# A change to a kernel

A Trainium2 kernel in Tile for eight cores. Each change is traced through the code before it is run; then its result is given, and at the end why.

## The inputs

From the reference program:

~~~python
kernel_name = 'mk_adj_resnorm_d2_adj_r2_6dec98'
~~~

The reference program's inputs, by name, type and shape, before any split over the cores:

~~~text
x: bfloat16 [32, 256, 384]
adj: bfloat16 [32, 256, 256]
L0_gnn_W_left: bfloat16 [2, 384, 384]
L0_gnn_W_right: bfloat16 [2, 384, 384]
L0_gnn_W_lin: bfloat16 [2, 384, 384]
L0_gnn_b_lin: bfloat16 [2, 384]
L0_gnn_ln_a: bfloat16 [2, 384]
L0_gnn_ln_b: bfloat16 [2, 384]
L1_gnn_Wl: bfloat16 [2, 384, 384]
L1_gnn_bl: bfloat16 [2, 384]
L1_gnn_Ws: bfloat16 [2, 384, 384]
L1_gnn_bs: bfloat16 [2, 384]
L1_gnn_Wr: bfloat16 [2, 384, 384]
L1_gnn_br: bfloat16 [2, 384]
L1_gnn_ln_w: bfloat16 [2, 384]
L1_gnn_ln_b: bfloat16 [2, 384]
~~~

## The kernel

This version passes the check below.

~~~python
import math
import concourse.tile as tile
from concourse import bass, mybir
from concourse.libnrt import PhysicalAddress, get_dma_mask_from_physical, logical_to_physical_core_id
P = 128
S = 256
D = 384
NB = 4
OFFSET = 2
MANUAL = lambda ET: {ET.PE, ET.DVE, ET.Activation, ET.Pool}
BF = mybir.dt.bfloat16
F32 = mybir.dt.float32
ALU = mybir.AluOpType
ACT = mybir.ActivationFunctionType
AX = mybir.AxisListType
TEMPER = float(math.sqrt(D))
def input_shard_spec():
    eight = ("core_a", "core_b", "hbm")
    spec = {"x": (eight, None, None), "adj": (eight, None, None)}
    for nm in "lsr":
        spec[f"L1_gnn_W{nm}"] = (None, eight, None)
    return spec
def kernel(tc: tile.TileContext, ins: dict, outs: list) -> None:
    nc = tc.nc
    ET = mybir.EngineType
    out = outs[0]
    from contextlib import ExitStack
    with ExitStack() as es:
        const = es.enter_context(tc.tile_pool(name="const", bufs=1))
        stage = es.enter_context(tc.tile_pool(name="stage", bufs=2))
        work = es.enter_context(tc.tile_pool(name="work", bufs=3))
        small = es.enter_context(tc.tile_pool(name="small", bufs=8))
        psum = es.enter_context(tc.tile_pool(name="psum", bufs=8, space=bass.MemoryType.PSUM))
        def bank(shape, dt=F32):
            return psum.tile(shape, dt, tag="bank", name="bank")
        xs = [const.tile([P, 2, D], BF, name=f"x{b}") for b in range(NB)]
        adjs = [const.tile([P, 2, S], BF, name=f"adj{b}") for b in range(NB)]
        W, bc, bias3 = {}, {}, []
        def load_x(b):
            nc.sync.dma_start(out=xs[b][:], in_=ins["x"][b].rearrange("(i p) d -> p i d", p=P))
        def load_adj(b):
            nc.sync.dma_start(out=adjs[b][:], in_=ins["adj"][b].rearrange("(i p) d -> p i d", p=P))
        def load_w(name, l):
            if "left" in name or "right" in name:
                t = const.tile([P, 3, D], BF, name=f"{name}{l}")
            else:
                t = stage.tile([P, 3, D], BF, name="wstage")
            nc.sync.dma_start(out=t[:], in_=ins[name][l].rearrange("(c p) h -> p c h", p=P))
            W[name, l] = t
        def load_bc(name, l):
            t = const.tile([P, D], BF, name=f"bc_{name}{l}")
            nc.sync.dma_start(out=t[:], in_=ins[name][l].partition_broadcast(P))
            bc[name, l] = t
        load_x(0)
        load_w("L0_gnn_W_left", 0)
        load_w("L0_gnn_W_right", 0)
        load_adj(0)
        load_w("L0_gnn_W_lin", 0)
        load_bc("L0_gnn_b_lin", 0)
        load_x(1)
        load_adj(1)
        load_x(2)
        load_adj(2)
        load_x(3)
        load_adj(3)
        rows = const.tile([12, P], BF, name="rows")
        for k, nm in enumerate(("L0_gnn_ln_a", "L0_gnn_ln_b", "L1_gnn_ln_w", "L1_gnn_ln_b")):
            nc.sync.dma_start(out=rows[3 * k:3 * k + 3, :], in_=ins[nm][0].rearrange("(c p) -> c p", p=P))
        wsh = const.tile([96, 3, D], BF, name="wsh")
        for k, nm in enumerate("lrs"):
            nc.sync.dma_start(out=wsh[:, k, :], in_=ins[f"L1_gnn_W{nm}"][:].rearrange("l o h -> (l o) h"))
        load_w("L0_gnn_W_lin", 1)
        load_w("L0_gnn_W_left", 1)
        load_w("L0_gnn_W_right", 1)
        load_bc("L0_gnn_b_lin", 1)
        load_bc("L0_gnn_ln_a", 1)
        load_bc("L0_gnn_ln_b", 1)
        for l in range(2):
            t = const.tile([P, 3, D], BF, name=f"bias3{l}")
            for k, nm in enumerate("lrs"):
                nc.sync.dma_start(out=t[:, k, :], in_=ins[f"L1_gnn_b{nm}"][l].partition_broadcast(P))
            bias3.append(t)
        load_bc("L1_gnn_ln_w", 1)
        load_bc("L1_gnn_ln_b", 1)
        ones = const.tile([P, P], BF, name="ones")
        nc.vector.memset(ones[:], 1.0)
        ident = const.tile([P, P], BF, name="ident")
        nc.gpsimd.affine_select(out=ident[:], in_=ones[:], compare_op=ALU.is_equal, fill=0.0, base=0,
                                pattern=[[-1, P]], channel_multiplier=1)
        powc = const.tile([P, 4], F32, name="powc")
        nc.vector.memset(powc[:, 0:2], 0.5)
        nc.vector.memset(powc[:, 2:4], -0.5)
        hv = []
        for b in range(NB):
            t = const.tile([P, 2, 3, D + 2], BF, name=f"hv{b}")
            nc.gpsimd.memset(t[:, :, :, D:D + 2], 1.0)
            hv.append(t)
        wall = const.tile([P, 8, 864], BF, name="wall")
        everys = [const.tile([P, 7, 2 * D], BF, name=f"every{b}") for b in range(NB)]
        cols = const.tile([P, 12], F32, name="cols")
        A0, A1, AT = [None] * NB, [None] * NB, [None] * NB
        WT = {}
        def load_cols():
            pc = bank([P, 12], BF)
            nc.tensor.transpose(pc[:], rows[:], ident[0:12, 0:12])
            nc.vector.tensor_copy(cols[:], pc[:])
        def transpose_w(name, l):
            src = W[name, l]
            t = const.tile([P, 3, D], BF, name=f"T{name}{l}")
            for hc in range(3):
                ps = bank([P, 3, P], BF)
                for oc in range(3):
                    nc.tensor.transpose(ps[:, oc, :], src[:, oc, hc * P:(hc + 1) * P], ident[:])
                dst = t[:, hc, :].rearrange("p (o q) -> p o q", o=3)
                if hc == 1:
                    nc.scalar.copy(dst, ps[:])
                else:
                    nc.vector.tensor_copy(dst, ps[:])
            WT[name, l] = [t[:, hc, :] for hc in range(3)]
        def gather_w(cc):
            mine = const.tile([P, 3, 3, 96], BF, name="wmine")
            ps = bank([P, 3, 3, 96], BF)
            for k in range(3):
                for hc in range(3):
                    nc.tensor.transpose(ps[:, hc, k, :], wsh[:, k, hc * P:(hc + 1) * P], ident[0:96, 0:96])
            nc.scalar.copy(mine[:], ps[:])
            inc = cc.remote_dma_broadcast_einops(wall[:], mine[:].rearrange("p a b c -> p (a b c)"), remote_sem=cc.sems[NB],
                                                 repeat="R p f -> S p R f")
            cc.wait_inc(cc.sems[NB], inc, acquire=[wall[:]])
            for k, nm in enumerate("lrs"):
                for l in range(2):
                    WT[f"L1_gnn_W{nm}", l] = [wall[:, :, hc * 288 + k * 96 + l * 48:hc * 288 + k * 96 + l * 48 + 48] for hc in range(3)]
        def tri(out_ap, in_ap, cmp, sg):
            nc.gpsimd.affine_select(out=out_ap, in_=in_ap, compare_op=cmp, fill=0.0, base=0,
                                    pattern=[[0, 2], [-sg, P]], channel_multiplier=sg)
        def prep_adj(b):
            ps = bank([P, 4, P], BF)
            for J in range(2):
                for I in range(2):
                    nc.tensor.transpose(ps[:, 2 * J + I, :], adjs[b][:, I, J * P:(J + 1) * P], ident[:])
            at = const.tile([P, 4, P], BF, name=f"AT{b}")
            nc.vector.tensor_copy(at[:], ps[:])
            AT[b] = at
            A0[b] = const.tile([P, 6, P], BF, name=f"A0{b}")
            A1[b] = const.tile([P, 3, 2, P], BF, name=f"A1{b}")
        def prep_masks0(b):
            a0, at = A0[b], AT[b]
            dT = at[:, 0:4:3, :]
            dN = adjs[b][:].rearrange("p i (j q) -> p (i j) q", q=P)[:, 0:4:3, :]
            tri(a0[:, 0:5:4, :], dT, ALU.is_ge, 1)
            tri(a0[:, 1:6:4, :], dN, ALU.is_gt, -1)
            nc.gpsimd.tensor_copy(a0[:, 2, :], adjs[b][:, 0, P:S])
            nc.gpsimd.tensor_copy(a0[:, 3, :], at[:, 2, :])
        def prep_masks1(b):
            a1, dT = A1[b], AT[b][:, 0:4:3, :]
            tri(a1[:, 0], dT, ALU.is_gt, 1)
            tri(a1[:, 1], dT, ALU.is_gt, -1)
            tri(a1[:, 2], dT, ALU.is_equal, 1)
        def transpose_rows(b, src, scale=None, bias=None):
            hT = work.tile([P, 3, S], BF, name=f"hT{b}", bufs=2)
            ps = bank([P, 3, 2, P], BF)
            for c in range(3):
                for I in range(2):
                    nc.tensor.transpose(ps[:, c, I, :], src[:, I, c * P:(c + 1) * P], ident[:])
            pv = ps[:].rearrange("p c i q -> p c (i q)")
            if scale is None:
                nc.scalar.copy(hT[:], pv)
            else:
                for c in range(3):
                    nc.scalar.activation(hT[:, c, :], pv[:, c, :], ACT.Relu, scale=scale[:, c:c + 1], bias=bias[:, c:c + 1])
            return hT
        def project(hT, I, wt, dst, bias=None):
            ps = bank([P, D])
            for c in range(3):
                nc.tensor.matmul(ps[:], lhsT=hT[:, c, I * P:(I + 1) * P], rhs=wt[c], start=c == 0, stop=c == 2)
            if bias is None:
                nc.scalar.copy(dst, ps[:])
            else:
                nc.vector.tensor_tensor(dst, ps[:], bias, ALU.add)
        def row_stats(srcs):
            st = small.tile([P, 2, 6], F32, name="st")
            mv = small.tile([P, 2, 2], F32, name="mv")
            for I in range(2):
                nc.vector.bn_stats(st[:, I, :], srcs[I])
            for I in range(2):
                nc.vector.bn_aggr(mv[:, I, :], st[:, I, :])
            return mv
        def pow_(dst, src, k):
            nc.gpsimd.tensor_tensor(dst, src, powc[:, 2 * k:2 * k + 2], ALU.pow)
        def neg_shift(mv, r):
            nb = small.tile([P, 2], F32, name="nb")
            nc.vector.scalar_tensor_tensor(nb[:], mv[:, :, 0], -1.0, r[:], ALU.mult, ALU.mult)
            return nb
        def normalise(srcs, r, nb):
            nz = work.tile([P, 2, D], BF, name="nz", bufs=4)
            for I in range(2):
                nc.scalar.activation(nz[:, I, :], srcs[I], ACT.Identity, scale=r[:, I:I + 1], bias=nb[:, I:I + 1])
            return nz
        def shifted(res, bvec):
            bx = work.tile([P, 2, D], BF, name="bx", bufs=4)
            nc.gpsimd.tensor_tensor(bx[:], res[:], bvec[:].unsqueeze(1).to_broadcast([P, 2, D]), ALU.add)
            return bx
        def residual_norm(nz, a, bx, res, dst):
            t1 = work.tile([P, 2, D], BF, name="t1", bufs=2)
            nc.vector.tensor_tensor(t1[:], nz[:], a[:].unsqueeze(1).to_broadcast([P, 2, D]), ALU.mult)
            nc.gpsimd.tensor_tensor(t1[:], t1[:], bx[:], ALU.add)
            yield
            y = work.tile([P, 2, D], BF, name="y", bufs=2)
            nc.vector.tensor_tensor(y[:], t1[:], res[:], ALU.max)
            mv = row_stats([y[:, 0, :], y[:, 1, :]])
            ve = small.tile([P, 2], F32, name="ve")
            nc.vector.tensor_scalar(ve[:], mv[:, :, 1], 1e-5, None, ALU.add)
            r = small.tile([P, 2], F32, name="r")
            pow_(r[:], ve[:], 1)
            yield
            for I in range(2):
                nc.vector.tensor_scalar(dst[:, I, :], y[:, I, :], mv[:, I, 0:1], r[:, I:I + 1], ALU.subtract, ALU.mult)
        def l0_layer(b, l, hT):
            w = (W["L0_gnn_W_left", l], W["L0_gnn_W_right", l])
            PT = [work.tile([P, 3, S], BF, name=f"PT{k}", bufs=2) for k in range(2)]
            flat = [(k, hc) for k in range(2) for hc in range(3)]
            for g in range(3):
                ps = bank([P, 2, S])
                for k in range(2):
                    side, hc = flat[2 * g + k]
                    for oc in range(3):
                        nc.tensor.matmul(ps[:, k, :], lhsT=w[side][:, oc, hc * P:(hc + 1) * P], rhs=hT[:, oc, :], start=oc == 0, stop=oc == 2)
                if g == 0:
                    nc.scalar.copy(PT[0][:, 0:2, :], ps[:])
                elif g == 2:
                    nc.scalar.copy(PT[1][:, 1:3, :], ps[:])
                else:
                    nc.scalar.copy(PT[0][:, 2, :], ps[:, 0, :])
                    nc.vector.tensor_copy(PT[1][:, 0, :], ps[:, 1, :])
            yield
            for I in range(2):
                project(hT, I, WT["L0_gnn_W_lin", l], hv[b][:, I, 0, 0:D], bc["L0_gnn_b_lin", l][:])
            yield
            um = work.tile([P, 6, P], F32, name="um", bufs=2)
            for J in range(2):
                ps = bank([P, 3, P])
                wide, lone = (PT[1], PT[0]) if J == 0 else (PT[0], PT[1])
                w0 = 1 - J
                for c in range(3):
                    nc.tensor.matmul(ps[:, w0:w0 + 2, :], lhsT=hT[:, c, J * P:(J + 1) * P], rhs=wide[:, c, :], start=c == 0, stop=c == 2)
                for c in range(3):
                    nc.tensor.matmul(ps[:, 2 * J, :], lhsT=hT[:, c, J * P:(J + 1) * P], rhs=lone[:, c, J * P:(J + 1) * P],
                                     start=c == 0, stop=c == 2)
                nc.vector.tensor_tensor(um[:, 3 * J:3 * J + 3, :], ps[:], A0[b][:, 3 * J:3 * J + 3, :], ALU.mult)
            nc.vector.tensor_tensor(um[:, 1:5:3, :], um[:, 1:5:3, :], um[:, 0:6:5, :], ALU.add)
            E = work.tile([P, 4, P], BF, name="E", bufs=4)
            nc.scalar.activation(E[:], um[:, 1:5, :], ACT.Exp, scale=1.0 / TEMPER)
            yield
            Em = work.tile([P, 4, P], BF, name="Em")
            nc.vector.tensor_tensor(Em[:], E[:], AT[b][:], ALU.mult)
            yield
            ctx = []
            for I in range(2):
                ps = bank([P, D + 1])
                for J in range(2):
                    nc.tensor.matmul(ps[:], lhsT=Em[:, 2 * J + I, :], rhs=hv[b][:, J, 0, 0:D + 1], start=J == 0, stop=J == 1)
                ctx.append(ps)
            srcs = [c[:, 0:D] for c in ctx]
            mv = row_stats(srcs)
            sg = small.tile([P, 2], F32, name="sg")
            pow_(sg[:], mv[:, :, 1], 0)
            se = small.tile([P, 2], F32, name="se")
            for I in range(2):
                nc.vector.tensor_scalar(se[:, I:I + 1], ctx[I][:, D:D + 1], 1e-10, 1e-3, ALU.add, ALU.mult)
            yield
            den = small.tile([P, 2], F32, name="den")
            nc.vector.scalar_tensor_tensor(den[:], sg[:], math.sqrt(D / (D - 1.0)), se[:], ALU.mult, ALU.add)
            r = small.tile([P, 2], F32, name="r")
            nc.vector.reciprocal(r[:], den[:])
            nz = normalise(srcs, r, neg_shift(mv, r))
            yield
            return nz
        def l1_layer(b, l, hT, tail=None):
            ps = bank([P, 2, S])
            for J in range(2):
                for c in range(3):
                    nc.tensor.matmul(ps[:, J, :], lhsT=hT[:, c, J * P:(J + 1) * P], rhs=hT[:, c, :],
                                     start=J == 0 and c == 0, stop=False, skip_group_check=True)
            m = small.tile([P, 2], F32, name="m")
            nc.vector.tensor_reduce(m[:], ps[:], axis=AX.X, op=ALU.max)
            dg = work.tile([P, 2, P], BF, name="dg")
            for I in range(2):
                nc.vector.tensor_scalar(dg[:, I, :], ident[:], m[:, I:I + 1], -1.0, ALU.mult, ALU.mult)
            yield
            for I in range(2):
                for k, nm in enumerate("lrs"):
                    project(hT, I, WT[f"L1_gnn_W{nm}", l], hv[b][:, I, k, 0:D], bias3[l][:, k, :] if I else None)
                if I == 0:
                    nc.gpsimd.tensor_tensor(hv[b][:, 0, :, 0:D], hv[b][:, 0, :, 0:D], bias3[l][:], ALU.add)
                    for J in range(2):
                        nc.tensor.matmul(ps[:, J, :], lhsT=ones[:], rhs=dg[:].rearrange("p i q -> p (i q)"), start=False, stop=J == 1,
                                         skip_group_check=True)
                    E = work.tile([P, 4, P], BF, name="E", bufs=4)
                    nc.scalar.activation(E[:].rearrange("p (a b) c -> p a (b c)", a=2), ps[:], ACT.Exp, scale=1.0 / TEMPER)
                    yield
            Ed = work.tile([P, 3, 2, P], BF, name="Ed")
            Eo = work.tile([P, 2, P], BF, name="Eo")
            nc.gpsimd.tensor_tensor(Eo[:], E[:, 1:3, :], AT[b][:, 1:3, :], ALU.mult)
            nc.vector.tensor_tensor(Ed[:], E[:, 0:4:3, :].unsqueeze(1).to_broadcast([P, 3, 2, P]), A1[b][:], ALU.mult)
            yield
            ctx = []
            for I in range(2):
                pc = bank([P, D + 2])
                for k in range(3):
                    nc.tensor.matmul(pc[:, 0:D + 1], lhsT=Ed[:, k, I, :], rhs=hv[b][:, I, k, 0:D + 1], start=k == 0, stop=False, skip_group_check=True)
                nc.tensor.matmul(pc[:, 0:D + 1], lhsT=Eo[:, 1 - I, :], rhs=hv[b][:, 1 - I, I, 0:D + 1], start=False, stop=False,
                                 skip_group_check=True)
                for J in range(2):
                    nc.tensor.matmul(pc[:, D + 1:D + 2], lhsT=E[:, 2 * J + I, :], rhs=ones[:, 0:1], start=False, stop=J == 1, skip_group_check=True)
                ctx.append(pc)
            if tail is not None:
                yield from tail(ctx)
                return
            srcs = [c[:, 0:D] for c in ctx]
            mv = row_stats(srcs)
            v = small.tile([P, 2], F32, name="v")
            variance(v, mv, ctx)
            r = small.tile([P, 2], F32, name="r")
            pow_(r[:], v[:], 1)
            yield
            nz = normalise(srcs, r, neg_shift(mv, r))
            yield
            return nz
        def variance(v, mv, ctx):
            n = len(ctx)
            sz = small.tile([P, n, 2], F32, name=f"sz{n}")
            for I in range(n):
                nc.vector.tensor_copy(sz[:, I, :], ctx[I][:, D:D + 2])
            q = small.tile([P, n], F32, name=f"q{n}")
            nc.vector.scalar_tensor_tensor(q[:], sz[:, :, 1], 1e-10, sz[:, :, 0], ALU.mult, ALU.add)
            q2 = small.tile([P, n], F32, name=f"q2{n}")
            nc.vector.scalar_tensor_tensor(q2[:], q[:], 1e-12, q[:], ALU.mult, ALU.mult)
            nc.vector.tensor_tensor(v[:], q2[:], mv[:, :, 1], ALU.add)
        def last_norm(b, ctx, a, bx, res, cc):
            T = lambda shape, nm, dt=F32: small.tile(shape, dt, name=f"z{nm}", bufs=2)
            R = range(2)
            st, mv, v, r, nb, st2, mv2, ve, r2 = ([T(sh, f"{k}", F32) for _ in R] for k, sh in enumerate(
                ([P, 6], [P, 1, 2], [P, 1], [P, 1], [P, 1], [P, 6], [P, 2], [P, 1], [P, 1])))
            nz = work.tile([P, 2, D], BF, name="nz", bufs=4)
            t1 = work.tile([P, 2, D], BF, name="t1", bufs=2)
            y = work.tile([P, 2, D], BF, name="y", bufs=2)
            o = work.tile([P, 2, D], BF, name="o", bufs=2)
            for I in R:
                nc.vector.bn_stats(st[I][:], ctx[I][:, 0:D])
                nc.vector.bn_aggr(mv[I][:, 0, :], st[I][:])
                variance(v[I], mv[I], [ctx[I]])
                nc.gpsimd.tensor_tensor(r[I][:], v[I][:], powc[:, 2:3], ALU.pow)
            yield
            for I in R:
                nc.vector.scalar_tensor_tensor(nb[I][:], mv[I][:, :, 0], -1.0, r[I][:], ALU.mult, ALU.mult)
                nc.scalar.activation(nz[:, I, :], ctx[I][:, 0:D], ACT.Identity, scale=r[I][:], bias=nb[I][:])
                nc.vector.tensor_tensor(t1[:, I, :], nz[:, I, :], a[:], ALU.mult)
                nc.vector.tensor_tensor(t1[:, I, :], t1[:, I, :], bx[:, I, :], ALU.add)
                nc.vector.tensor_tensor(y[:, I, :], t1[:, I, :], res[:, I, :], ALU.max)
                nc.vector.bn_stats(st2[I][:], y[:, I, :])
                nc.vector.bn_aggr(mv2[I][:], st2[I][:])
                nc.vector.tensor_scalar(ve[I][:], mv2[I][:, 1:2], 1e-5, None, ALU.add)
                nc.gpsimd.tensor_tensor(r2[I][:], ve[I][:], powc[:, 2:3], ALU.pow)
            for I in R:
                nc.vector.tensor_scalar(o[:, I, :], y[:, I, :], mv2[I][:, 0:1], r2[I][:], ALU.subtract, ALU.mult)
                send(cc, b, o, I)
        def batch(b, cc):
            hT = transpose_rows(b, xs[b])
            prep_adj(b)
            if b == 0:
                transpose_w("L0_gnn_W_lin", 0)
            prep_masks0(b)
            yield
            nz = yield from l0_layer(b, 0, hT)
            if b == 0:
                load_cols()
            prep_masks1(b)
            hT = transpose_rows(b, nz, cols[:, 0:3], cols[:, 3:6])
            if b == 0:
                transpose_w("L0_gnn_W_lin", 1)
                gather_w(cc)
            yield
            bx = shifted(xs[b], bc["L0_gnn_ln_b", 1])
            nz = yield from l0_layer(b, 1, hT)
            x1 = work.tile([P, 2, D], BF, name=f"x1{b}", bufs=1)
            yield from residual_norm(nz, bc["L0_gnn_ln_a", 1], bx, xs[b], x1)
            yield
            hT = transpose_rows(b, x1)
            yield
            nz = yield from l1_layer(b, 0, hT)
            hT = transpose_rows(b, nz, cols[:, 6:9], cols[:, 9:12])
            bx = shifted(x1, bc["L1_gnn_ln_b", 1])
            yield
            a = bc["L1_gnn_ln_w", 1]
            if b == NB - 1:
                yield from l1_layer(b, 1, hT, lambda ctx: last_norm(b, ctx, a, bx, x1, cc))
                return
            nz = yield from l1_layer(b, 1, hT)
            o = work.tile([P, 2, D], BF, name="o", bufs=2)
            yield from residual_norm(nz, a, bx, x1, o)
            send(cc, b, o)
        def send(cc, b, o, part=None):
            parts = range(2) if part is None else [part]
            lo, hi = parts[0] * D, (parts[-1] + 1) * D
            sem = cc.sems[b if not part else NB + 1]
            ov = out[:].rearrange("(r bb) (i p) d -> bb i p r d", r=8, p=P)
            for arm in tc.SwitchCoreId([ET.Pool, ET.SP]):
                base = arm.logical - arm.logical % 8
                phys = [logical_to_physical_core_id(base + r, arm.node_id_4 & 1, trn_type="TRN2") for r in range(8)]
                rank = arm.logical % 8
                root = PhysicalAddress.from_phys(phys[0], node_id=arm.node_id_4)
                masks = [get_dma_mask_from_physical(p, phys[0]) for p in phys]
                if rank:
                    cc.remote_dma(everys[b][:, rank - 1, lo:hi], o[:].rearrange("p i d -> p (i d)")[:, lo:hi], remote_sem=sem,
                                  pid=root.pnc, routing_id=root.rid, dma_engine_mask=masks[rank])
                else:
                    cc.wait_inc(sem, sum(m.bit_count() for m in masks[1:]), acquire=[everys[b][:, :, lo:hi]])
                    for I in parts:
                        nc.sync.dma_start(out=ov[b, I, :, 0, :], in_=o[:, I, :])
                    for I in parts:
                        nc.sync.dma_start(out=ov[b, I, :, 1:8, :], in_=everys[b][:, :, I * D:(I + 1) * D])
        with tc.collective(replica_groups=[list(range(8))], shared_outs=[wall[:]] + [e[:] for e in everys], sems=NB + 2) as cc, \
                tc.manual_schedule(engines=MANUAL(ET)):
            gens = [batch(b, cc) for b in range(NB)]
            live = list(range(NB))
            t = 0
            while live:
                for b in list(live):
                    if t >= b * OFFSET:
                        try:
                            next(gens[b])
                        except StopIteration:
                            live.remove(b)
                t += 1
~~~

## The check

Each version is built for the chip and then run in the instruction-level simulator with its race detector on. The run must end, and the outputs must be finite and agree with the reference within bounds. A version can fail by a data race, a semaphore race, a deadlock, NaN or inf, wrong values, a read of memory that it has not written, or a refusal by the build. The simulator fills memory that was never written with NaN and refuses most reads of bytes that still belong to an earlier tile. Tile gives a tile its slot at its first write; tiles of one tag take their slots in the order in which the code first writes them, while other ready work may be reordered; a deadlock over slots is found when the kernel is built. The race detector takes semaphore waits and drains, with what follows from them, as order. Queue order serves between TensorE's matmuls and transposes, except in the row-tile case below; on another engine it does not order a compute instruction's write after an earlier compute instruction's read, whatever the distance. It also counts as data races, when nothing orders them, two engines on one PSUM bank and 32-partition quadrant, reads included; two matmuls from different row tiles of one tiling mode into one bank and quadrant; and two Pool instructions in which different Q7 cores both read or both write the same 16 partitions, the cores being counted from each operand's start partition. A wait on an engine's compute instruction covers its earlier compute instructions. Most reads of SBUF or PSUM bytes last written under another tensor's name are refused, padding included.

## Change 1, to the kernel above

~~~diff
--- before.py
+++ after.py
@@ -6,7 +6,15 @@
 S = 256
 D = 384
 NB = 4
-OFFSET = 2
+ORDER = (
+    "0000000000000001010101010101010101010101010120120120120120120120120120120120120120120123012301230123"
+    "0123012301230123012301230123012301230123012301230123012301230123012301230123012301230123012301230123"
+    "0123012301230123012301230123012301230123012301230123012301230123012301230123012301230123012301230123"
+    "0123012301230123012301230123012301230123012301230123012301230123012301230123012301230123012301230123"
+    "0123012301230123012301230123012301230123012301230123012301230123012301230123012301230123012301230123"
+    "0123012301230123012301230123012301230123012301230123012301230123012301230123012301230123012301231231"
+    "23123123123123123123123123123123123123232323232323232323232323232333333333333333"
+)
 MANUAL = lambda ET: {ET.PE, ET.DVE, ET.Activation, ET.Pool}
 BF = mybir.dt.bfloat16
 F32 = mybir.dt.float32
@@ -107,29 +115,34 @@
         def transpose_w(name, l):
             src = W[name, l]
             t = const.tile([P, 3, D], BF, name=f"T{name}{l}")
+            WT[name, l] = [t[:, hc, :] for hc in range(3)]
             for hc in range(3):
                 ps = bank([P, 3, P], BF)
                 for oc in range(3):
                     nc.tensor.transpose(ps[:, oc, :], src[:, oc, hc * P:(hc + 1) * P], ident[:])
                 dst = t[:, hc, :].rearrange("p (o q) -> p o q", o=3)
+                yield
                 if hc == 1:
                     nc.scalar.copy(dst, ps[:])
                 else:
                     nc.vector.tensor_copy(dst, ps[:])
-            WT[name, l] = [t[:, hc, :] for hc in range(3)]
+                yield
         def gather_w(cc):
             mine = const.tile([P, 3, 3, 96], BF, name="wmine")
             ps = bank([P, 3, 3, 96], BF)
             for k in range(3):
                 for hc in range(3):
                     nc.tensor.transpose(ps[:, hc, k, :], wsh[:, k, hc * P:(hc + 1) * P], ident[0:96, 0:96])
+            yield
             nc.scalar.copy(mine[:], ps[:])
+            yield
             inc = cc.remote_dma_broadcast_einops(wall[:], mine[:].rearrange("p a b c -> p (a b c)"), remote_sem=cc.sems[NB],
                                                  repeat="R p f -> S p R f")
             cc.wait_inc(cc.sems[NB], inc, acquire=[wall[:]])
             for k, nm in enumerate("lrs"):
                 for l in range(2):
                     WT[f"L1_gnn_W{nm}", l] = [wall[:, :, hc * 288 + k * 96 + l * 48:hc * 288 + k * 96 + l * 48 + 48] for hc in range(3)]
+            yield
         def tri(out_ap, in_ap, cmp, sg):
             nc.gpsimd.affine_select(out=out_ap, in_=in_ap, compare_op=cmp, fill=0.0, base=0,
                                     pattern=[[0, 2], [-sg, P]], channel_multiplier=sg)
@@ -138,6 +151,7 @@
             for J in range(2):
                 for I in range(2):
                     nc.tensor.transpose(ps[:, 2 * J + I, :], adjs[b][:, I, J * P:(J + 1) * P], ident[:])
+            yield
             at = const.tile([P, 4, P], BF, name=f"AT{b}")
             nc.vector.tensor_copy(at[:], ps[:])
             AT[b] = at
@@ -162,21 +176,26 @@
             for c in range(3):
                 for I in range(2):
                     nc.tensor.transpose(ps[:, c, I, :], src[:, I, c * P:(c + 1) * P], ident[:])
+            yield
             pv = ps[:].rearrange("p c i q -> p c (i q)")
             if scale is None:
                 nc.scalar.copy(hT[:], pv)
+                yield
             else:
                 for c in range(3):
                     nc.scalar.activation(hT[:, c, :], pv[:, c, :], ACT.Relu, scale=scale[:, c:c + 1], bias=bias[:, c:c + 1])
+                    yield
             return hT
         def project(hT, I, wt, dst, bias=None):
             ps = bank([P, D])
             for c in range(3):
                 nc.tensor.matmul(ps[:], lhsT=hT[:, c, I * P:(I + 1) * P], rhs=wt[c], start=c == 0, stop=c == 2)
+            yield
             if bias is None:
                 nc.scalar.copy(dst, ps[:])
             else:
                 nc.vector.tensor_tensor(dst, ps[:], bias, ALU.add)
+            yield
         def row_stats(srcs):
             st = small.tile([P, 2, 6], F32, name="st")
             mv = small.tile([P, 2, 2], F32, name="mv")
@@ -191,10 +210,11 @@
             nb = small.tile([P, 2], F32, name="nb")
             nc.vector.scalar_tensor_tensor(nb[:], mv[:, :, 0], -1.0, r[:], ALU.mult, ALU.mult)
             return nb
-        def normalise(srcs, r, nb):
+        def normalise(ctx, r, nb):
             nz = work.tile([P, 2, D], BF, name="nz", bufs=4)
             for I in range(2):
-                nc.scalar.activation(nz[:, I, :], srcs[I], ACT.Identity, scale=r[:, I:I + 1], bias=nb[:, I:I + 1])
+                nc.scalar.activation(nz[:, I, :], ctx[I][:, 0:D], ACT.Identity, scale=r[:, I:I + 1], bias=nb[:, I:I + 1])
+                yield
             return nz
         def shifted(res, bvec):
             bx = work.tile([P, 2, D], BF, name="bx", bufs=4)
@@ -203,6 +223,7 @@
         def residual_norm(nz, a, bx, res, dst):
             t1 = work.tile([P, 2, D], BF, name="t1", bufs=2)
             nc.vector.tensor_tensor(t1[:], nz[:], a[:].unsqueeze(1).to_broadcast([P, 2, D]), ALU.mult)
+            yield
             nc.gpsimd.tensor_tensor(t1[:], t1[:], bx[:], ALU.add)
             yield
             y = work.tile([P, 2, D], BF, name="y", bufs=2)
@@ -210,11 +231,13 @@
             mv = row_stats([y[:, 0, :], y[:, 1, :]])
             ve = small.tile([P, 2], F32, name="ve")
             nc.vector.tensor_scalar(ve[:], mv[:, :, 1], 1e-5, None, ALU.add)
+            yield
             r = small.tile([P, 2], F32, name="r")
             pow_(r[:], ve[:], 1)
             yield
             for I in range(2):
                 nc.vector.tensor_scalar(dst[:, I, :], y[:, I, :], mv[:, I, 0:1], r[:, I:I + 1], ALU.subtract, ALU.mult)
+            yield
         def l0_layer(b, l, hT):
             w = (W["L0_gnn_W_left", l], W["L0_gnn_W_right", l])
             PT = [work.tile([P, 3, S], BF, name=f"PT{k}", bufs=2) for k in range(2)]
@@ -225,6 +248,7 @@
                     side, hc = flat[2 * g + k]
                     for oc in range(3):
                         nc.tensor.matmul(ps[:, k, :], lhsT=w[side][:, oc, hc * P:(hc + 1) * P], rhs=hT[:, oc, :], start=oc == 0, stop=oc == 2)
+                yield
                 if g == 0:
                     nc.scalar.copy(PT[0][:, 0:2, :], ps[:])
                 elif g == 2:
@@ -232,10 +256,9 @@
                 else:
                     nc.scalar.copy(PT[0][:, 2, :], ps[:, 0, :])
                     nc.vector.tensor_copy(PT[1][:, 0, :], ps[:, 1, :])
-            yield
-            for I in range(2):
-                project(hT, I, WT["L0_gnn_W_lin", l], hv[b][:, I, 0, 0:D], bc["L0_gnn_b_lin", l][:])
-            yield
+                yield
+            for I in range(2):
+                yield from project(hT, I, WT["L0_gnn_W_lin", l], hv[b][:, I, 0, 0:D], bc["L0_gnn_b_lin", l][:])
             um = work.tile([P, 6, P], F32, name="um", bufs=2)
             for J in range(2):
                 ps = bank([P, 3, P])
@@ -246,8 +269,12 @@
                 for c in range(3):
                     nc.tensor.matmul(ps[:, 2 * J, :], lhsT=hT[:, c, J * P:(J + 1) * P], rhs=lone[:, c, J * P:(J + 1) * P],
                                      start=c == 0, stop=c == 2)
+                yield
                 nc.vector.tensor_tensor(um[:, 3 * J:3 * J + 3, :], ps[:], A0[b][:, 3 * J:3 * J + 3, :], ALU.mult)
+                if J == 0:
+                    yield
             nc.vector.tensor_tensor(um[:, 1:5:3, :], um[:, 1:5:3, :], um[:, 0:6:5, :], ALU.add)
+            yield
             E = work.tile([P, 4, P], BF, name="E", bufs=4)
             nc.scalar.activation(E[:], um[:, 1:5, :], ACT.Exp, scale=1.0 / TEMPER)
             yield
@@ -255,32 +282,40 @@
             nc.vector.tensor_tensor(Em[:], E[:], AT[b][:], ALU.mult)
             yield
             ctx = []
+            st = small.tile([P, 2, 6], F32, name="st")
             for I in range(2):
                 ps = bank([P, D + 1])
                 for J in range(2):
                     nc.tensor.matmul(ps[:], lhsT=Em[:, 2 * J + I, :], rhs=hv[b][:, J, 0, 0:D + 1], start=J == 0, stop=J == 1)
                 ctx.append(ps)
-            srcs = [c[:, 0:D] for c in ctx]
-            mv = row_stats(srcs)
+                yield
+                nc.vector.bn_stats(st[:, I, :], ps[:, 0:D])
+                yield
+            mv = small.tile([P, 2, 2], F32, name="mv")
+            for I in range(2):
+                nc.vector.bn_aggr(mv[:, I, :], st[:, I, :])
+            se = small.tile([P, 2], F32, name="se")
+            for I in range(2):
+                nc.vector.tensor_scalar(se[:, I:I + 1], ctx[I][:, D:D + 1], 1e-10, 1e-3, ALU.add, ALU.mult)
+            yield
             sg = small.tile([P, 2], F32, name="sg")
             pow_(sg[:], mv[:, :, 1], 0)
-            se = small.tile([P, 2], F32, name="se")
-            for I in range(2):
-                nc.vector.tensor_scalar(se[:, I:I + 1], ctx[I][:, D:D + 1], 1e-10, 1e-3, ALU.add, ALU.mult)
             yield
             den = small.tile([P, 2], F32, name="den")
             nc.vector.scalar_tensor_tensor(den[:], sg[:], math.sqrt(D / (D - 1.0)), se[:], ALU.mult, ALU.add)
             r = small.tile([P, 2], F32, name="r")
             nc.vector.reciprocal(r[:], den[:])
-            nz = normalise(srcs, r, neg_shift(mv, r))
-            yield
+            nb = neg_shift(mv, r)
+            yield
+            nz = yield from normalise(ctx, r, nb)
             return nz
-        def l1_layer(b, l, hT, tail=None):
+        def l1_layer(b, l, hT, apart=False):
             ps = bank([P, 2, S])
             for J in range(2):
                 for c in range(3):
                     nc.tensor.matmul(ps[:, J, :], lhsT=hT[:, c, J * P:(J + 1) * P], rhs=hT[:, c, :],
                                      start=J == 0 and c == 0, stop=False, skip_group_check=True)
+            yield
             m = small.tile([P, 2], F32, name="m")
             nc.vector.tensor_reduce(m[:], ps[:], axis=AX.X, op=ALU.max)
             dg = work.tile([P, 2, P], BF, name="dg")
@@ -289,21 +324,29 @@
             yield
             for I in range(2):
                 for k, nm in enumerate("lrs"):
-                    project(hT, I, WT[f"L1_gnn_W{nm}", l], hv[b][:, I, k, 0:D], bias3[l][:, k, :] if I else None)
+                    yield from project(hT, I, WT[f"L1_gnn_W{nm}", l], hv[b][:, I, k, 0:D], bias3[l][:, k, :] if I else None)
+                    if I == 0 and k == 1:
+                        for J in range(2):
+                            nc.tensor.matmul(ps[:, J, :], lhsT=ones[:], rhs=dg[:].rearrange("p i q -> p (i q)"), start=False, stop=J == 1,
+                                             skip_group_check=True)
+                        yield
+                        E = work.tile([P, 4, P], BF, name="E", bufs=4)
+                        nc.scalar.activation(E[:].rearrange("p (a b) c -> p a (b c)", a=2), ps[:], ACT.Exp, scale=1.0 / TEMPER)
+                        yield
                 if I == 0:
                     nc.gpsimd.tensor_tensor(hv[b][:, 0, :, 0:D], hv[b][:, 0, :, 0:D], bias3[l][:], ALU.add)
-                    for J in range(2):
-                        nc.tensor.matmul(ps[:, J, :], lhsT=ones[:], rhs=dg[:].rearrange("p i q -> p (i q)"), start=False, stop=J == 1,
-                                         skip_group_check=True)
-                    E = work.tile([P, 4, P], BF, name="E", bufs=4)
-                    nc.scalar.activation(E[:].rearrange("p (a b) c -> p a (b c)", a=2), ps[:], ACT.Exp, scale=1.0 / TEMPER)
-                    yield
-            Ed = work.tile([P, 3, 2, P], BF, name="Ed")
-            Eo = work.tile([P, 2, P], BF, name="Eo")
-            nc.gpsimd.tensor_tensor(Eo[:], E[:, 1:3, :], AT[b][:, 1:3, :], ALU.mult)
-            nc.vector.tensor_tensor(Ed[:], E[:, 0:4:3, :].unsqueeze(1).to_broadcast([P, 3, 2, P]), A1[b][:], ALU.mult)
-            yield
+                    yield
+                    Eo = work.tile([P, 2, P], BF, name="Eo")
+                    nc.gpsimd.tensor_tensor(Eo[:], E[:, 1:3, :], AT[b][:, 1:3, :], ALU.mult)
+                    yield
+                    Ed = work.tile([P, 3, 2, P], BF, name="Ed")
+                    nc.vector.tensor_tensor(Ed[:], E[:, 0:4:3, :].unsqueeze(1).to_broadcast([P, 3, 2, P]), A1[b][:], ALU.mult)
+                    yield
             ctx = []
+            st = small.tile([P, 2, 6], F32, name="st")
+            mv = small.tile([P, 2, 2], F32, name="mv")
+            v = small.tile([P, 2], F32, name="v")
+            r = small.tile([P, 2], F32, name="r")
             for I in range(2):
                 pc = bank([P, D + 2])
                 for k in range(3):
@@ -313,92 +356,91 @@
                 for J in range(2):
                     nc.tensor.matmul(pc[:, D + 1:D + 2], lhsT=E[:, 2 * J + I, :], rhs=ones[:, 0:1], start=False, stop=J == 1, skip_group_check=True)
                 ctx.append(pc)
-            if tail is not None:
-                yield from tail(ctx)
-                return
-            srcs = [c[:, 0:D] for c in ctx]
-            mv = row_stats(srcs)
-            v = small.tile([P, 2], F32, name="v")
-            variance(v, mv, ctx)
-            r = small.tile([P, 2], F32, name="r")
-            pow_(r[:], v[:], 1)
-            yield
-            nz = normalise(srcs, r, neg_shift(mv, r))
-            yield
+                yield
+                nc.vector.bn_stats(st[:, I, :], pc[:, 0:D])
+                if apart:
+                    variance(v, mv, st, ctx, [I])
+                    yield
+                    nc.gpsimd.tensor_tensor(r[:, I:I + 1], v[:, I:I + 1], powc[:, 2:3], ALU.pow)
+                yield
+            if not apart:
+                variance(v, mv, st, ctx, range(2))
+                yield
+                pow_(r[:], v[:], 1)
+                yield
+            nb = neg_shift(mv, r)
+            yield
+            nz = yield from normalise(ctx, r, nb)
             return nz
-        def variance(v, mv, ctx):
-            n = len(ctx)
-            sz = small.tile([P, n, 2], F32, name=f"sz{n}")
-            for I in range(n):
-                nc.vector.tensor_copy(sz[:, I, :], ctx[I][:, D:D + 2])
-            q = small.tile([P, n], F32, name=f"q{n}")
-            nc.vector.scalar_tensor_tensor(q[:], sz[:, :, 1], 1e-10, sz[:, :, 0], ALU.mult, ALU.add)
-            q2 = small.tile([P, n], F32, name=f"q2{n}")
-            nc.vector.scalar_tensor_tensor(q2[:], q[:], 1e-12, q[:], ALU.mult, ALU.mult)
-            nc.vector.tensor_tensor(v[:], q2[:], mv[:, :, 1], ALU.add)
-        def last_norm(b, ctx, a, bx, res, cc):
-            T = lambda shape, nm, dt=F32: small.tile(shape, dt, name=f"z{nm}", bufs=2)
-            R = range(2)
-            st, mv, v, r, nb, st2, mv2, ve, r2 = ([T(sh, f"{k}", F32) for _ in R] for k, sh in enumerate(
-                ([P, 6], [P, 1, 2], [P, 1], [P, 1], [P, 1], [P, 6], [P, 2], [P, 1], [P, 1])))
-            nz = work.tile([P, 2, D], BF, name="nz", bufs=4)
+        def variance(v, mv, st, ctx, rows):
+            lo, hi = rows[0], rows[-1] + 1
+            q = small.tile([P, 2], F32, name="q")
+            q2 = small.tile([P, 2], F32, name="q2")
+            for I in rows:
+                nc.vector.scalar_tensor_tensor(q[:, I:I + 1], ctx[I][:, D + 1:D + 2], 1e-10, ctx[I][:, D:D + 1], ALU.mult, ALU.add)
+                nc.vector.bn_aggr(mv[:, I, :], st[:, I, :])
+            nc.vector.scalar_tensor_tensor(q2[:, lo:hi], q[:, lo:hi], 1e-12, q[:, lo:hi], ALU.mult, ALU.mult)
+            nc.vector.tensor_tensor(v[:, lo:hi], q2[:, lo:hi], mv[:, lo:hi, 1], ALU.add)
+        def last_norm(b, nz, a, bx, res, cc):
             t1 = work.tile([P, 2, D], BF, name="t1", bufs=2)
             y = work.tile([P, 2, D], BF, name="y", bufs=2)
             o = work.tile([P, 2, D], BF, name="o", bufs=2)
-            for I in R:
-                nc.vector.bn_stats(st[I][:], ctx[I][:, 0:D])
-                nc.vector.bn_aggr(mv[I][:, 0, :], st[I][:])
-                variance(v[I], mv[I], [ctx[I]])
-                nc.gpsimd.tensor_tensor(r[I][:], v[I][:], powc[:, 2:3], ALU.pow)
-            yield
-            for I in R:
-                nc.vector.scalar_tensor_tensor(nb[I][:], mv[I][:, :, 0], -1.0, r[I][:], ALU.mult, ALU.mult)
-                nc.scalar.activation(nz[:, I, :], ctx[I][:, 0:D], ACT.Identity, scale=r[I][:], bias=nb[I][:])
+            st = small.tile([P, 2, 6], F32, name="st")
+            mv = small.tile([P, 2, 2], F32, name="mv")
+            ve = small.tile([P, 2], F32, name="ve")
+            r = small.tile([P, 2], F32, name="r")
+            for I in range(2):
                 nc.vector.tensor_tensor(t1[:, I, :], nz[:, I, :], a[:], ALU.mult)
                 nc.vector.tensor_tensor(t1[:, I, :], t1[:, I, :], bx[:, I, :], ALU.add)
                 nc.vector.tensor_tensor(y[:, I, :], t1[:, I, :], res[:, I, :], ALU.max)
-                nc.vector.bn_stats(st2[I][:], y[:, I, :])
-                nc.vector.bn_aggr(mv2[I][:], st2[I][:])
-                nc.vector.tensor_scalar(ve[I][:], mv2[I][:, 1:2], 1e-5, None, ALU.add)
-                nc.gpsimd.tensor_tensor(r2[I][:], ve[I][:], powc[:, 2:3], ALU.pow)
-            for I in R:
-                nc.vector.tensor_scalar(o[:, I, :], y[:, I, :], mv2[I][:, 0:1], r2[I][:], ALU.subtract, ALU.mult)
+                nc.vector.bn_stats(st[:, I, :], y[:, I, :])
+                nc.vector.bn_aggr(mv[:, I, :], st[:, I, :])
+                nc.vector.tensor_scalar(ve[:, I:I + 1], mv[:, I, 1:2], 1e-5, None, ALU.add)
+                yield
+                nc.gpsimd.tensor_tensor(r[:, I:I + 1], ve[:, I:I + 1], powc[:, 2:3], ALU.pow)
+                yield
+            for I in range(2):
+                nc.vector.tensor_scalar(o[:, I, :], y[:, I, :], mv[:, I, 0:1], r[:, I:I + 1], ALU.subtract, ALU.mult)
+                yield
                 send(cc, b, o, I)
+                yield
         def batch(b, cc):
-            hT = transpose_rows(b, xs[b])
-            prep_adj(b)
+            hT = yield from transpose_rows(b, xs[b])
+            yield from prep_adj(b)
             if b == 0:
-                transpose_w("L0_gnn_W_lin", 0)
+                yield from transpose_w("L0_gnn_W_lin", 0)
             prep_masks0(b)
             yield
             nz = yield from l0_layer(b, 0, hT)
             if b == 0:
                 load_cols()
+                yield
             prep_masks1(b)
-            hT = transpose_rows(b, nz, cols[:, 0:3], cols[:, 3:6])
+            yield
             if b == 0:
-                transpose_w("L0_gnn_W_lin", 1)
-                gather_w(cc)
-            yield
+                yield from transpose_w("L0_gnn_W_lin", 1)
+                yield from gather_w(cc)
+            hT = yield from transpose_rows(b, nz, cols[:, 0:3], cols[:, 3:6])
             bx = shifted(xs[b], bc["L0_gnn_ln_b", 1])
+            yield
             nz = yield from l0_layer(b, 1, hT)
             x1 = work.tile([P, 2, D], BF, name=f"x1{b}", bufs=1)
             yield from residual_norm(nz, bc["L0_gnn_ln_a", 1], bx, xs[b], x1)
-            yield
-            hT = transpose_rows(b, x1)
-            yield
+            hT = yield from transpose_rows(b, x1)
             nz = yield from l1_layer(b, 0, hT)
-            hT = transpose_rows(b, nz, cols[:, 6:9], cols[:, 9:12])
+            hT = yield from transpose_rows(b, nz, cols[:, 6:9], cols[:, 9:12])
             bx = shifted(x1, bc["L1_gnn_ln_b", 1])
             yield
             a = bc["L1_gnn_ln_w", 1]
-            if b == NB - 1:
-                yield from l1_layer(b, 1, hT, lambda ctx: last_norm(b, ctx, a, bx, x1, cc))
+            apart = b == NB - 1
+            nz = yield from l1_layer(b, 1, hT, apart)
+            if apart:
+                yield from last_norm(b, nz, a, bx, x1, cc)
                 return
-            nz = yield from l1_layer(b, 1, hT)
             o = work.tile([P, 2, D], BF, name="o", bufs=2)
             yield from residual_norm(nz, a, bx, x1, o)
             send(cc, b, o)
+            yield
         def send(cc, b, o, part=None):
             parts = range(2) if part is None else [part]
             lo, hi = parts[0] * D, (parts[-1] + 1) * D
@@ -422,13 +464,6 @@
         with tc.collective(replica_groups=[list(range(8))], shared_outs=[wall[:]] + [e[:] for e in everys], sems=NB + 2) as cc, \
                 tc.manual_schedule(engines=MANUAL(ET)):
             gens = [batch(b, cc) for b in range(NB)]
-            live = list(range(NB))
-            t = 0
-            while live:
-                for b in list(live):
-                    if t >= b * OFFSET:
-                        try:
-                            next(gens[b])
-                        except StopIteration:
-                            live.remove(b)
-                t += 1
+            for c in ORDER:
+                print("UNIT", c, nc.next_id(), flush=True)
+                next(gens[int(c)], None)
~~~

### Trace

1. Hunks in order.
- `ORDER` replaces `OFFSET`; it fixes which batch advances next.
- `transpose_w`, `gather_w`, `prep_adj`, `transpose_rows`, `project`, `normalise` and `residual_norm` gain yields. `WT[name, l]` is set before its copies.
- `l0_layer`: yields between matmuls and evacuation (tags `bank`, `PT0`, `PT1`, `um`, `E`, `st`, `mv`); `se` moves ahead of `sg`.
- `l1_layer`: the `ones` matmuls move after k=1; `Eo` and `Ed` move into the `I == 0` arm; `apart` replaces `tail`.
- `variance` drops `sz` and reads PSUM columns D and D+1 directly. `last_norm` takes `nz`.
- `batch` uses `yield from`; `gather_w` now precedes `transpose_rows`. The driver uses `next(gens[int(c)], None)` plus a print.

2. Does `ORDER` finish every generator? Yields in `l0_layer`: 6 (g) + 4 (project) + 4 (um) + 1 (E) + 1 (Em) + 4 (ctx) + 1 + 1 + 1 + 2 = 25. `l1_layer` gives 28 either way. Batches 1 and 2 need 4+25+1+4+1+25+5+2+28+4+1+28+5+1 = 134 units; batch 0 needs 16 more, 150; batch 3 needs 136. Line 1 of `ORDER` is 14 zeros, 14 of "01", 14 of "012" (14+28+42 = 84 characters), then "0123" four times. The tail is 14 each of "123", "23" and "3", so each digit occurs 170 times. Surplus calls return `None`. Every generator ends; the offset between batches is 14 rounds.

3. Can batch 1 read `WT["L0_gnn_W_lin", 0]` before its copies are written, now that the list is set early? The copies are in batch 0's units 5, 7 and 9; batch 1 starts in round 15. `cols` is written in unit 36 of batch 0; batch 1 reads it in unit 32, round 46. The layer 1 transposes end at unit 43, against batch 1's project at unit 42, round 56. Closed.

4. Do PSUM banks run out? A batch holds at most two: `ps` plus one project bank, or two `ctx` banks. Four batches hold at most 8, which is `bufs=8`, and the releases precede the ninth allocation in code order. Closed.

5. Is the new `variance` legal? `scalar_tensor_tensor(q..., ctx[I][:, D + 1:D + 2], 1e-10, ctx[I][:, D:D + 1], ...)` takes two tensor inputs from PSUM. The Trainium skill's PSUM page says a VectorE instruction may take at most one tensor input from PSUM, the second being read as zeros with no error. That would drop the column D term, multiplied by 1e-12 after squaring; it could matter in value only slightly, or be refused by the builder, whose check for this is not printed. It stands as a later suspicion.

6. Do tags with few buffers survive the new interleaving? `t1` and `y` (`bufs=2`): batch 0 is in its first `residual_norm` in rounds 77–81, batch 1 (units 61–65) in 75–79, batch 2 in 89–93. Two live, closed. `nz` and `bx` have four slots and one live per batch, closed.

7. `PT0`, from `work.tile([P, 3, S], BF, name=f"PT{k}", bufs=2)`, is first written by `nc.scalar.copy(PT[0][:, 0:2, :], ps[:])`, unit 2 of `l0_layer`. Its last reader is the J=1 matmul with `wide = PT[0]`, unit 13. Rounds are position + 14b.
- Batch 3, first `l0_layer` at units 5–29: write at unit 6, last read at unit 17, rounds 48–59.
- Batch 1, second `l0_layer` at units 36–60: write at 37, last read at 48, rounds 51–62.
- Batch 0, second `l0_layer`: units 10 (masks0), 11–35 (first layer), 36 (`load_cols`), 37 (masks1), 38–43, 44–46, 47–50, 51 (`bx`), so 52–76. Write at 53, last read at 64.
- Batch 2: first layer in rounds 34–45, done; second from round 65.
In round 53 batch 0 asks for a third slot while batches 3 and 1 hold both.

8. Does batch 0's ScalarE copy merely wait until batch 3 frees its slot? The earliest release is batch 3's J=1 matmul in round 59. `tc.manual_schedule(engines=MANUAL(ET))` names PE, DVE, Activation and Pool, so these queues follow the code order; ScalarE is also strict FIFO by the Trainium skill's TensorE page. ScalarE therefore stands at the round 53 copy. Batch 3 needs no later ScalarE work to reach that matmul: its last `PT` copy was at unit 10, round 52, and `project` there evacuates on VectorE.

9. Does TensorE reach it? Its code order before it includes batch 2 in round 59, and "2" precedes "3" in a round. Batch 2 is at unit 31: unit 30 is `prep_masks1`, 31 is the transposes of `nz` in `transpose_rows`. That `nz` is written by `normalise` on ScalarE at units 28 and 29, rounds 56 and 57, behind the stalled round 53 copy. So TensorE waits on ScalarE's `nz`, ScalarE waits on a `PT0` slot, and that slot waits on a matmul behind TensorE's transposes. Batch 1's slot is released only in round 62, later still. The cycle is closed.

10. Does VectorE add to it? Batch 0's `nc.vector.tensor_copy(PT[1][:, 0, :], ps[:, 1, :])` in round 55 asks for a third `PT1` likewise, against batch 3's last read in round 59. VectorE then holds back batch 3's project evacuation in round 56. This is a second obstruction of the same kind.

11. Weighing: the slot cycle over `PT0` is fixed by `ORDER` and independent of timing, and a deadlock over slots is found when the kernel is built, before any value is computed. The two PSUM inputs of `variance` come second: they need either a refusal by the builder or a numeric effect, neither settled by the printed lines. The forecast is a deadlock at build over `PT0`/`PT1`.

Verdict before the run: it deadlocks (chance of passing: 6 in 100).

### Result

The version deadlocked.

~~~text
concourse.bass_interp.DeadlockException: Deadlock detected!
Tile PT0_755 (needed by I-777, InstTensorCopy from kernel.py::253) is waiting for a slot of tag 'PT0' (without tag= or offset=, a tile's tag is its name) of pool 'work' (bufs=2); all of that tag's slots are held by PT0_684, PT0_723.
Tile bank_832 (needed by I-833, InstMatmult from kernel.py::250) is waiting for a slot of tag 'bank' (without tag= or offset=, a tile's tag is its name) of pool 'psum' (bufs=8); all of that tag's slots are held by bank_709, bank_743, bank_757, bank_765, bank_789, bank_794, bank_802, bank_827.
If the tiles on a line above must be live at the same time, raise bufs= for their tag or give some of them another tag.
~~~

## Trying a fix

Steps 7 to 9 found it: PT0_755 is batch 0's third slot request, against PT0_684 and PT0_723 of batches 3 and 1; bank_832 queues behind. Three slots for PT0 and PT1 keep `ORDER`. Step 5's two PSUM inputs in `variance` are mended through `sz`.

~~~diff
--- before.py
+++ after.py
@@ -241,5 +241,5 @@
         def l0_layer(b, l, hT):
             w = (W["L0_gnn_W_left", l], W["L0_gnn_W_right", l])
-            PT = [work.tile([P, 3, S], BF, name=f"PT{k}", bufs=2) for k in range(2)]
+            PT = [work.tile([P, 3, S], BF, name=f"PT{k}", bufs=3) for k in range(2)]
             flat = [(k, hc) for k in range(2) for hc in range(3)]
             for g in range(3):
@@ -377,6 +377,8 @@
             q = small.tile([P, 2], F32, name="q")
             q2 = small.tile([P, 2], F32, name="q2")
+            sz = small.tile([P, 2, 2], F32, name="sz")
             for I in rows:
-                nc.vector.scalar_tensor_tensor(q[:, I:I + 1], ctx[I][:, D + 1:D + 2], 1e-10, ctx[I][:, D:D + 1], ALU.mult, ALU.add)
+                nc.vector.tensor_copy(sz[:, I, :], ctx[I][:, D:D + 2])
+                nc.vector.scalar_tensor_tensor(q[:, I:I + 1], sz[:, I, 1:2], 1e-10, sz[:, I, 0:1], ALU.mult, ALU.add)
                 nc.vector.bn_aggr(mv[:, I, :], st[:, I, :])
             nc.vector.scalar_tensor_tensor(q2[:, lo:hi], q[:, lo:hi], 1e-12, q[:, lo:hi], ALU.mult, ALU.mult)
~~~

Counted in code order, PT0 and PT1 peak at three live tiles in rounds 53 to 59; batch 2 asks again in round 65, after batch 0's last read in 64. `um` peaks at two, `Ed` and `Eo` at three, the banks at eight, all within their slots. The additions cost 3072 and 256 bytes per partition, about 208,300 in all against about 212,800. A miscounted tag or hidden reserved space is the main risk. Chance of passing: 88 in 100.

The patched version passed the check.

The run confirms that three slots for `PT0` and `PT1` remove the deadlock with `ORDER` unchanged; the patched version was not run on a chip. The patch cures the fault and adds no order; the slots cost 3072 bytes per partition and `sz` 256 more. Two counts in the try are off: `PT1` has three live tiles only from round 55, and by the same count the banks peak at seven, not eight. A different stagger in `ORDER` would be the other place to mend. The hunk with `sz` was never run alone, so neither its need nor its effect is proven.

## Why change 1 failed

The check states the rule: a tile takes its slot at its first write, and tiles of one tag are first written in code order. Tile releases the slot only after every access to the tile, so a request beyond `bufs` waits for a release. If that release comes later in code order, it can still happen, unless it needs work that stands behind the stalled request. Here it does: batch 0's copy of round 53 holds ScalarE, the banks that wait behind it, such as batch 0's own `bank_757`, stay held, and the matmuls that would release a `PT0` tile stand on TensorE behind the one that lacks a bank. Before the change a `PT` tile lived through three coarse units, and `OFFSET = 2` kept at most two live.

On a chip. The build stops while the instructions are being ordered, so no program exists and nothing reaches a chip.

The trace in hindsight. The forecast of the trace and its cause are right. Step 7 decided it: rounds 48, 51 and 53 against releases in 59 and 62 recount correctly, and match the two holders.

Step 9 ends the cycle at batch 2's transposes in round 59. That edge exists, but the message shows TensorE halting earlier, for a bank, likely in round 56. Step 4's "at most 8" holds in code order, and did not follow the banks once ScalarE stalls. The patched version passes with `bufs=8` for the banks unchanged.

Step 8's claim that batch 3 needs no later ScalarE work does not hold. Two of the held banks are likely batch 3's `project` banks of rounds 53 and 55, which VectorE must free, and VectorE itself stands behind a ScalarE copy, likely from round 53. Step 10's `PT1` request in round 55 is real in the code, but it places VectorE's stop too late: the message does not report that request, and batch 3's round 54 evacuation is likely already held back.

Step 5's two PSUM inputs remain not run: the build stopped first. The patched version lacks them, since it copies to `sz`, so its pass does not show what the check would have made of them.

To carry over. When an issue order is rewritten or units are split finer, list for each few-buffer tag the first write and last read per batch in the new order, and check whether a request beyond `bufs` comes before the release that it waits for. If it does, check whether that release needs the request itself or anything queued behind it, for instance through data, through a tag's slots or through the same or another engine's queue; if so, it is a deadlock.
